# A change to a kernel

A Trainium2 kernel in raw Bass. Each change is traced through the code before it is run; then its result is given, and at the end why.

## The inputs

From the reference program:

~~~python
kernel_name = 'mk_xattn_ffn_d2_seqx_r4_8d9725'
~~~

The reference program's inputs, by name, type and shape:

~~~text
x: float32 [8, 512, 256]
ctx_1024: float32 [8, 512, 256]
mask_Bx1xSxS2_if1: int32 [8, 1, 512, 512]
L0_xattn_W_Q: float32 [16, 256, 64]
L0_xattn_W_K: float32 [16, 256, 64]
L0_xattn_W_V: float32 [16, 256, 64]
L0_xattn_W_O: float32 [16, 64, 256]
L0_xattn_b_Q: float32 [16, 64]
L0_xattn_b_K: float32 [16, 64]
L0_xattn_b_V: float32 [16, 64]
L0_xattn_b_O: float32 [256]
L0_ffn_rhs: float32 [256, 256]
L1_xattn_w_q: float32 [256, 256]
L1_xattn_w_k: float32 [256, 256]
L1_xattn_w_v: float32 [256, 256]
L1_xattn_w_o: float32 [256, 256]
L1_ffn_g1: float32 [256]
L1_ffn_g2: float32 [256]
L1_ffn_wq: float32 [256, 256]
L1_ffn_wk: float32 [256, 64]
L1_ffn_wv: float32 [256, 64]
L1_ffn_wo: float32 [256, 256]
L1_ffn_gate: float32 [256, 4]
L1_ffn_w1: float32 [4, 256, 768]
L1_ffn_w2: float32 [4, 768, 256]
L1_ffn_w3: float32 [4, 256, 768]
~~~

## The kernel

This version passes the check below. Parts that the changes do not touch are left out, as marked.

~~~python
from contextlib import ExitStack
import concourse.bass as bass
from concourse import mybir
F32 = mybir.dt.float32
F32R = mybir.dt.float32r
BF16 = mybir.dt.bfloat16
FP8 = mybir.dt.float8e4
U16 = mybir.dt.uint16
I32 = mybir.dt.int32
U32 = mybir.dt.uint32
ACT = mybir.ActivationFunctionType
ALU = mybir.AluOpType
AX = mybir.AxisListType.X
P = 128
B, S, D = 8, 512, 256
TT = S // P
# ... lines 17 to 23 left out
ROWS_AT = {3: 0, 2: 512, 0: 1024, 1: 1280}
ROW_SETS = ((0, 1), (2,), (3,))
COLS_AT = {0: 0, 1: 512, 3: 896, 2: 1024}
class Steps:
    def __init__(self, engine, sem, per_batch=0, batch=None, passed=None, offset=0):
        self.engine, self.sem, self.per, self.batch = engine, sem, per_batch, batch
# ... lines 30 to 33 left out
    def wait(self):
        base = 0 if self.batch is None else self.batch * self.per
        self.engine.wait_ge(self.sem, base + self.n)
        if self.batch is not None:
            self.engine.sem_inc(self.passed, 1)
    def end(self):
        assert self.batch is None or self.n == self.last, (self.n, self.last)
# ... lines 41 to 122 left out
def phase_l0_attention(nc, X, consts, wts_ld, x, ctx, W_Q, W_K, W_V, W_O, b_Q, b_K, b_V, b_O):
    ident, identb, identr, mask_qk = (consts[n] for n in ("ident", "identb", "identr", "mask_qk"))
    SLOTS = 4
    N, NPAIR = B * H, H // 2
# ... lines 127 to 129 left out
    with ExitStack() as stack:
# ... lines 131 to 133 left out
        ps = stack.enter_context(nc.psum_tensor("l0_ps", [P, 4096], F32))
        ROWS, TURNED, MISC, OUT = 0, 1536, 3072, 3584
        PROBS_AT = (0, 128, 384, 768)
# ... lines 137 to 154 left out
        zT = sb("zT", [P, NPAIR, S])
# ... lines 156 to 213 left out
        def _(sp):
# ... lines 215 to 231 left out
            def spread(to, rows, pair, src, signal):
                for m in (2 * pair, 2 * pair + 1):
                    sp.dma_start(to[rows, m % SLOTS, :].bitcast(F32), src[half_of(m), pair % 2, :].bitcast(F32)
                                 ).then_inc(signal[pair % 2], 16)
            load_ctx(1)
            for n, i, h in steps(-LEAD):
                pair = queries_in(n)
                if pair is not None:
# ... lines 240 to 242 left out
                    spread(Q1, slice(0, DH0), pair, Q_hi, q_put)
                    sp.wait_ge(q_lo, pair + 1)
                    spread(Q1, slice(DH0, P), pair, Q_lo, q_put)
                pair = keys_in(n)
                if pair is not None:
                    sp.wait_ge(k_hi, pair + 1)
                    spread(K1, slice(0, DH0), pair, K_hi, k_put)
                    spread(K1, slice(DH0, P), pair, K_hi, k_put)
# ... lines 251 to 257 left out
        def _(pool):
# ... lines 259 to 273 left out
            def add_bias(i, t):
                pool.wait_ge(xn_ready, i + 1)
                xt = rows_of(X, i, t)
                pool.tensor_tensor(xt, xt, bo[:, :], ALU.add).then_inc(bias_added, 1)
# ... lines 278 to 298 left out
        def _(dve):
# ... lines 300 to 375 left out
            def take_turned(n):
# ... lines 377 to 379 left out
                dve.tensor_copy(probs[:, n % SLOTS, 1024:CAUSAL], ps[:, TURNED + 1024:TURNED + CAUSAL]).then_inc(taken_2, 1)
# ... lines 381 to 408 left out
            def add_out(i, quad, half):
# ... lines 410 to 414 left out
                dve.tensor_tensor(xb, xb, ps[:, OUT:OUT + 512], ALU.add).then_inc(x_done, 1)
            dve.wait_ge(tables_ready, 3)
            for n, i, h in steps(-LEAD):
# ... lines 418 to 421 left out
                if queries_in(n) is not None:
# ... lines 423 to 428 left out
                if keys_in(n) is not None:
# ... lines 430 to 436 left out
        def _(act):
            def copy_x(i):
# ... lines 439 to 441 left out
                at = MISC if i == 0 else OUT
                act.activation(xnT[:, i % 2, :, :].rearrange("p c n -> p (c n)"), ps[:, at:at + S].bitcast(BF16),
                               ACT.Copy).then_inc(xnT_ready, 1)
            def copy_ctx(i):
# ... lines 446 to 449 left out
                act.activation(ctxT[:, i % 2, :, :].rearrange("p c n -> p (c n)"), ps[:, OUT:OUT + S].bitcast(BF16),
                               ACT.Copy).then_inc(ctxT_ready, 1)
            def take_v(i, u):
# ... lines 453 to 455 left out
                at = TURNED + 512 * (u % 2) if i == 0 else OUT
                act.activation(V[:, i % 2, u // 2, u % 2 * 512:(u % 2 + 1) * 512], ps[:, at:at + 512], ACT.Copy
                               ).then_inc(v_taken, 1)
            def exponent(n):
                if n >= 2:
                    act.wait_ge(turned_2, n - 1)
                for k, blocks in enumerate(SETS):
                    act.wait_ge(max_ready, ALL_SETS * n + k + 1)
                    for qt in blocks:
                        at, to, w = ROWS + ROWS_AT[qt], PROBS_AT[qt], (qt + 1) * P
                        act.activation(row_probs[:, n % 2, to:to + w], ps[:, at:at + w], ACT.Exp,
# ... lines 467 to 482 left out
            def take_turned(n):
# ... lines 484 to 486 left out
                act.activation(probs[:, n % SLOTS, 0:1024], ps[:, TURNED:TURNED + 1024], ACT.Copy
                               ).then_inc(taken_013, 1)
            def take_z(p):
# ... lines 490 to 492 left out
                act.activation(zT[:, p % NPAIR, :], ps[:, OUT:OUT + S], ACT.Identity,
# ... lines 494 to 509 left out
            for n, i, h in steps(-LEAD):
                if keys_in(n) is not None:
# ... lines 512 to 514 left out
                if queries_in(n) is not None:
# ... lines 516 to 518 left out
                if pair_of(n) is not None:
# ... lines 520 to 528 left out
        def _(pe):
            def turn_x(i):
                pe.wait_ge(xn_ready, i + 1)
                at = MISC if i == 0 else OUT
                transposed(pe, ps[:, at:at + S].bitcast(BF16), xnb, identb).then_inc(turned_x, 1)
            def turn_ctx(i):
                pe.wait_ge(ctxb_ready, i + 1)
                transposed(pe, ps[:, OUT:OUT + S].bitcast(BF16), ctxb, identb).then_inc(turned_ctx, 1)
            def project_v(i, u):
                t, half = u // 2, u % 2
                at = TURNED + 512 * (u % 2) if i == 0 else OUT
# ... lines 540 to 584 left out
            def turn_probs(n):
# ... lines 586 to 590 left out
                for kbs, signal in (((0, 1, 3), turned_013), ((2,), turned_2)):
                    for kb in kbs:
                        for qt in range(kb, TT):
                            to, at = TURNED + COLS_AT[kb] + (qt - kb) * P, PROBS_AT[qt] + kb * P
                            mm = pe.transpose(ps[:, to:to + P], row_probs[:, n % 2, at:at + P], ident[:, :])
                    mm.then_inc(signal, 1)
            def weigh_v(p):
# ... lines 598 to 602 left out
                for kb in range(TT):
                    for e in range(2):
                        m = 2 * p + e
                        mm = pe.matmul(ps[e * DH0:(e + 1) * DH0, OUT + kb * P:OUT + S],
# ... lines 607 to 610 left out
            def project_out(i, quad, half):
                pe.wait_ge(z_ready, NPAIR * i + QUAD * (quad + 1))
                for p in range(QUAD * quad, QUAD * (quad + 1)):
                    for t in (0, 1):
                        q0 = (2 * half + t) * P
                        mm = pe.matmul(ps[:, OUT + t * D:OUT + (t + 1) * D], zT[:, p, q0:q0 + P], wo[:, p, :],
# ... lines 617 to 630 left out
            for n, i, h in steps(-LEAD):
                if keys_in(n) is not None:
# ... lines 633 to 635 left out
                if queries_in(n) is not None:
                    project_q(queries_in(n))
                for place in (FIRST, SECOND):
                    if place == SECOND and is_head(n):
                        turn_probs(n)
                    if place == FIRST and pair_of(n) is not None:
# ... lines 642 to 667 left out
GROUPS = H1 // GROUP
# ... lines 669 to 673 left out
PAIRS = H1 // 2
NP, NG = B * PAIRS, B * GROUPS
STACK_LD = 12 * 16
PACKED = GROUPS // 2
class PairHeads:
    def __init__(self, nc, stack, sem, causal, kv_heads, parts, wo):
        self.nc, self.sem, self.causal, self.kv_heads = nc, sem, causal, kv_heads
        self.parts, self.wo = parts, wo
        def sb(name, shape, dt=F32):
            return stack.enter_context(nc.sbuf_tensor(sem.phase + "_" + name, shape, dt))
        self.ps = stack.enter_context(nc.psum_tensor(sem.phase + "_ps", [P, 4096], F32))
        self.TURNED, self.OUT = 6 * BANK, 7 * BANK
        self.row_w = [(qt + 1) * P if causal else S for qt in range(TT)]
        self.first_q = [kb * P if causal else 0 for kb in range(TT)]
        if causal:
            self.cols_of, self.rows_of = [(0,), (1, 3), (2,)], [(3,), (2,), (1, 0)]
            self.probs_at, self.width = [0, 512, 1024, 896], CAUSAL
            self.turn_at, self.project_at, self.take_at = 1, (0, 1), (0, 0)
            self.weigh_at = {(0, 2): (0,), (1, 0): (1,), (1, 2): (2, 3)}
        else:
            self.cols_of, self.rows_of = [(0,), (1,), (2,), (3,)], [(0,), (1,), (2,), (3,)]
            self.probs_at, self.width = [0, 512, 1024, 1536], TT * S
            self.turn_at, self.project_at, self.take_at = 2, (1, 3), (1, 1)
            self.weigh_at = {(0, 1): (0,), (0, 3): (1,), (1, 0): (2,), (1, 1): (3,)}
        self.STAGES = len(self.cols_of)
        self.STEPS = NP + PAIRS + 2 + causal
        self.kv_group = kv_heads // GROUPS
        self.kv_slots = PAIRS if kv_heads == H1 else kv_heads
        self.units = [("rows", n, s) for n in range(2) for s in range(self.STAGES)]
        for n in range(NP):
            for s in range(self.STAGES):
                self.units += [("cols", n, s)] + ([("rows", n + 2, s)] if n + 2 < NP else [])
        self.unit = {u: k for k, u in enumerate(self.units)}
        self.QS = sb("QS", [P, PAIRS, S], F32R)
        self.KS = sb("KS", [P, self.kv_slots, S], F32R)
        self.QF = sb("QF", [P, 2, S], F32R)
        self.maxes = sb("maxes", [P, 3, (TT - 1) * (HALF + 1) + P], F32R)
        self.probs = sb("probs", [P, 4, 2, self.width])
        self.V = sb("V", [P, GROUPS, TT, self.kv_group, 2 * DH1])
        self.z_raw, self.sums = sb("z_raw", [P, S]), sb("sums", [P, S])
        self.z_odd, self.zT = sb("z_odd", [P, S]), sb("zT", [P, 2, PACKED, S])
        self.queries_set, self.keys_set = sem("queries_set"), sem("keys_set")
        self.stack_ld = [sem(f"stack_ld_{g}") for g in range(GROUPS)]
        self.v_ld = [sem(f"v_ld_{g}") for g in range(GROUPS)]
        self.rows_psum, self.row_max = sem("rows_psum"), sem("row_max")
        self.max_psum, self.max_taken = sem("max_psum"), sem("max_taken")
        self.cols_psum, self.probs_ready = sem("cols_psum"), sem("probs_ready")
        self.weighed, self.z_taken, self.sums_spread = sem("weighed"), sem("z_taken"), sem("sums_spread")
        self.log_ready, self.recip_ready = sem("log_ready"), sem("recip_ready")
        self.odd_ready, self.z_ready = sem("odd_ready"), sem("z_ready")
        self.out_psum, self.x_added = sem("out_psum"), sem("x_added")
    def maxima_after(self, n, s):
        return TT * n + sum(len(qts) for qts in self.rows_of[:s + 1])
    def probs_after(self, n, s):
        return self.STAGES * n + s + 1
    def at(self, kind, n, s):
        return 2 * BANK * (self.unit[kind, n, s] % 3)
# ... lines 731 to 736 stand in the diff
        g = n // 2 - 1 if n % 2 == 0 else (n - 1) // 2 - 1
        return g if 0 <= g < NG else None
    def group_taken_in(self, n):
        parity, _ = self.take_at
        g = (n - 3 - (1 - parity)) // 2
        return g if n % 2 == parity and 0 <= g < NG else None
    def clear_rows(self, eng, tile, g, value, signal, done=None):
        per = tile.shape[1] // GROUPS
        for e in range(2):
            eng.memset(tile[e * HALF:e * HALF + DH1, per * g:per * (g + 1), :].bitcast(F32), value).then_inc(signal, 1)
            if done is not None:
                eng.wait_ge(signal, done + e + 1)
    def set_queries(self, dve):
        self.clear_rows(dve, self.QS, 0, 0.0, self.queries_set)
    def set_keys(self, pool):
        self.clear_rows(pool, self.KS, 0, 1.0, self.keys_set, 0)
        pool.memset(self.maxes[:, :, :].bitcast(F32), 0.0).then_inc(self.keys_set, 1)
        pool.wait_ge(self.keys_set, 3)
        for g in range(1, GROUPS):
            self.clear_rows(pool, self.KS, g, 1.0, self.keys_set, self.set_before(g - 1))
            self.clear_rows(pool, self.QS, g, 0.0, self.keys_set, self.set_before(g - 1) + 2)
    def set_before(self, g):
        return 3 + 4 * g
    def load_group(self, sp, i, g, kinds=("q", "k")):
        if i:
            sp.wait_ge(self.cols_psum, self.probs_after(PAIRS * (i - 1) + 2 * g + 1, self.STAGES - 1))
        for to, what, per, order in (
                (self.QS, "q", 2, (0, 0, 1)), (self.KS, "k", 2 if self.kv_slots == PAIRS else 1, (0, 1, 0))):
            if what not in kinds:
                continue
            for e in range(2):
                for r, part in enumerate(order):
                    dst = to[e * HALF + (r + 1) * DH1:e * HALF + (r + 2) * DH1, :, :].bitcast(F32)
                    if per == 2:
                        rows = self.parts[what][i, part, 4 * g * DH1:4 * (g + 1) * DH1, :]
                        sp.dma_start(dst[:, 2 * g:2 * g + 2, :],
                                     rows.rearrange("(h e d) n -> e d h n", e=2, d=DH1)[e]
                                     ).then_inc(self.stack_ld[g], 16)
                    else:
                        sp.dma_start(dst[:, g, :], self.parts[what][i, part, g * DH1:(g + 1) * DH1, :]
                                     ).then_inc(self.stack_ld[g], 16)
    def load_values(self, sp, i, g):
        if i:
            sp.wait_ge(self.weighed, TT * (GROUPS * (i - 1) + g + 1))
        sp.dma_start(self.V[:, g, :, :, :].rearrange("p t h e -> p (t h e)"), self.parts["v"][i, g]
                     ).then_inc(self.v_ld[g], 16)
    def pe_program(self, pe, identb, identr, neg_ident, halves=None, masks=None, masks_ld=None,
                   wo_ld=None):
        ps = self.ps
        def keys_of(n):
            return (n % PAIRS) * self.kv_slots // PAIRS
        def wait_for_unit(kind, n, s):
            k = self.unit[kind, n, s]
            if k >= 3:
                was, m, r = self.units[k - 3]
                if was == "rows":
                    pe.wait_ge(self.row_max, self.maxima_after(m, r))
                else:
                    pe.wait_ge(self.probs_ready, self.probs_after(m, r))
        def score_rows(n, s):
            i, p, qts = n // PAIRS, n % PAIRS, self.rows_of[s]
# ... lines 798 to 804 left out
            to = self.at("rows", n, s)
            for qt in qts:
                w, off = self.row_w[qt], 2 * P * (qt != qts[0])
                for e in range(2):
                    half = slice(e * HALF, (e + 1) * HALF)
                    mm = pe.matmul(ps[:, to + e * BANK + off:to + e * BANK + off + w],
                                   self.QS[half, p, qt * P:(qt + 1) * P], self.KS[half, keys_of(n), 0:w],
                                   start=(qt == qts[0]), stop=not (masks or halves))
            if halves:
                pick, cut = halves
                for part in range(2):
                    for e in range(2):
                        half, diagonal = slice(e * HALF, (e + 1) * HALF), to + e * BANK + self.row_w[qts[0]] - P
                        mm = pe.matmul(ps[:, diagonal:diagonal + len(qts) * P].rearrange("p (b m) -> p b m", m=P),
                                       pick[half, part, :],
                                       cut[half, part, :].unsqueeze(1).to_broadcast([HALF, len(qts), P]),
                                       start=False, stop=(part == 1))
            if masks:
                for e in range(2):
                    mm = pe.matmul(ps[:, to + e * BANK:to + e * BANK + S], identb[:, :],
                                   masks[0][:, i % 2, qts[0], :], start=False, stop=True)
            mm.then_inc(self.rows_psum, 1)
        def turn_max(n):
            pe.matmul(ps[:, self.TURNED:self.TURNED + S], neg_ident[:, :], self.QS[:, n % PAIRS, :],
                      start=True, stop=False)
            pe.wait_ge(self.row_max, TT * (n + 1))
            for qt in range(TT):
                at, rows = qt * (HALF + 1), HALF + 1 if qt < TT - 1 else P
                mm = pe.matmul(ps[0:rows, self.TURNED + qt * P:self.TURNED + (qt + 1) * P],
                               self.maxes[:, n % 3, at:at + rows], identr[:, :], start=False, stop=(qt == TT - 1))
            mm.then_inc(self.max_psum, 1)
        def score_cols(n, s):
            if s == 0:
                pe.wait_ge(self.max_taken, n + 1)
            wait_for_unit("cols", n, s)
            to, kbs = self.at("cols", n, s), self.cols_of[s]
            for kb in kbs:
                q0, off = self.first_q[kb], self.probs_at[kb] - self.probs_at[kbs[0]]
                for e in range(2):
                    half = slice(e * HALF, (e + 1) * HALF)
                    mm = pe.matmul(ps[:, to + e * BANK + off:to + e * BANK + off + S - q0],
                                   self.KS[half, keys_of(n), kb * P:(kb + 1) * P], self.QF[half, n % 2, q0:S],
                                   start=(kb == kbs[0]), stop=not (masks or halves))
            if halves:
                pick, cut = halves
                for part in range(2):
                    for e in range(2):
                        half = slice(e * HALF, (e + 1) * HALF)
                        blocks = ps[:, to + e * BANK:to + (e + 1) * BANK].rearrange("p (b m) -> p b m", m=P)
                        mm = pe.matmul(blocks[:, 0:3 * len(kbs) - 2:3, :], cut[half, part, :],
                                       pick[half, part, :].unsqueeze(1).to_broadcast([HALF, len(kbs), P]),
                                       start=False, stop=(part == 1))
            if masks:
                for e in range(2):
                    mm = pe.matmul(ps[:, to + e * BANK:to + e * BANK + S], identb[:, :],
                                   masks[1][:, n // PAIRS % 2, kbs[0], :], start=False, stop=True)
            mm.then_inc(self.cols_psum, 1)
        def weigh(g, kb, n):
            if kb == 0:
                pe.wait_ge(self.probs_ready, self.probs_after(2 * g + 1, self.STAGES - 1))
# ... lines 865 to 872 stand in the diff
                               self.V[:, g % GROUPS, kb, j % self.kv_group, :],
                               self.probs[:, (2 * g + j // 2) % 4, j % 2, to:to + S - q0],
                               start=(kb == 0), stop=(kb == TT - 1))
            mm.then_inc(self.weighed, 1)
        def project_out(n):
            i, t = self.projection_at(n)
# ... lines 879 to 889 stand in the diff
        pe.wait_ge(self.keys_set, 3)
        for n in range(2):
            for s in range(self.STAGES):
                score_rows(n, s)
            if n == 0:
                turn_max(0)
        for n in range(self.STEPS):
            g = self.group_weighed_in(n)
            for s in range(self.STAGES):
                if n < NP:
                    score_cols(n, s)
                if n + 2 < NP:
                    score_rows(n + 2, s)
                if s == self.turn_at and n + 1 < NP:
                    turn_max(n + 1)
                if g is not None:
                    for kb in self.weigh_at.get((n % 2, s), ()):
                        weigh(g, kb, n)
                if self.project_at == (n % 2, s) and self.projection_at(n):
                    project_out(n)
    def dve_program(self, dve, add):
        ps = self.ps
        def row_max(n, s):
            if s == 0 and n >= 3:
                dve.wait_ge(self.max_psum, n - 2)
            dve.wait_ge(self.rows_psum, self.STAGES * n + s + 1)
            to, qts = self.at("rows", n, s), self.rows_of[s]
            for qt in qts:
                off, slot = 2 * P * (qt != qts[0]), qt * (HALF + 1)
                dve.tensor_reduce(self.maxes[:, n % 3, slot:slot + HALF + 1:HALF],
                                  ps[:, to:to + 2 * BANK].rearrange("p (e m) -> p e m", e=2
                                                                    )[:, :, off:off + self.row_w[qt]],
                                  AX, ALU.max).then_inc(self.row_max, 1)
        def take(g):
            dve.wait_ge(self.weighed, TT * (g + 1))
            if g:
                dve.wait_ge(self.z_ready, g)
            dve.tensor_copy(self.z_raw[:, :], ps[:, self.OUT:self.OUT + S]).then_inc(self.z_taken, 1)
        def spread(g):
            dve.wait_ge(self.z_taken, g + 1)
            dve.stream_shuffle(self.sums[:, :], self.z_raw[:, :], [DH1 * (1 - g % 2)] * 32
                               ).then_inc(self.sums_spread, 1)
        dve.wait_ge(self.keys_set, 3)
        for n in range(2):
            for s in range(self.STAGES):
                row_max(n, s)
        for n in range(self.STEPS + 1):
            g = self.group_taken_in(n)
            for s in range(self.STAGES):
                if n + 2 < NP:
# ... lines 940 to 950 stand in the diff
        def take_max(n):
            act.wait_ge(self.max_psum, n + 1)
            act.activation(self.QF[:, n % 2, :], ps[:, self.TURNED:self.TURNED + S], ACT.Copy, scale=-1.0
                           ).then_inc(self.max_taken, 1)
        def exponent(n, s):
            act.wait_ge(self.cols_psum, self.probs_after(n, s))
            if s == 0 and n >= 4:
                act.wait_ge(self.weighed, TT * ((n - 4) // 2 + 1))
            at, kbs = self.at("cols", n, s), self.cols_of[s]
            to, w = self.probs_at[kbs[0]], sum(S - self.first_q[kb] for kb in kbs)
            act.activation(self.probs[:, n % 4, :, to:to + w],
                           ps[:, at:at + 2 * BANK].rearrange("p (e m) -> p e m", e=2)[:, :, 0:w], ACT.Exp,
                           scale=DH1 ** -0.5).then_inc(self.probs_ready, 1)
        def invert_sums(g):
            act.wait_ge(self.sums_spread, g + 1)
            act.activation(self.sums[:, :], self.sums[:, :], ACT.Ln).then_inc(self.log_ready, 1)
            act.wait_ge(self.log_ready, g + 1)
            act.activation(self.sums[:, :], self.sums[:, :], ACT.Exp, scale=-1.0, bias=keep[:, g % 2:g % 2 + 1]
                           ).then_inc(self.recip_ready, 1)
        take_max(0)
        for n in range(NP + 3):
            for s in range(self.STAGES):
                if n < NP:
                    exponent(n, s)
                if s == self.turn_at and n + 1 < NP:
                    take_max(n + 1)
                if n >= 4 and n % 2 == 0 and s == (2 if self.causal else 1):
                    invert_sums(n // 2 - 2)
    def scale_z(self, pool, g):
        i = g // GROUPS
        to = self.zT[:, i % 2, g % GROUPS // 2, :]
        pool.wait_ge(self.recip_ready, g + 1)
        if g % 2 == 0:
            if i >= 2:
                pool.wait_ge(self.out_psum, TT * (i - 1))
            pool.tensor_tensor(to, self.z_raw[:, :], self.sums[:, :], ALU.mult).then_inc(self.z_ready, 1)
        else:
            pool.tensor_tensor(self.z_odd[:, :], self.z_raw[:, :], self.sums[:, :], ALU.mult
                               ).then_inc(self.odd_ready, 1)
            pool.wait_ge(self.odd_ready, g // 2 + 1)
            pool.wait_ge(self.z_ready, g)
            pool.tensor_tensor(to, to, self.z_odd[:, :], ALU.add).then_inc(self.z_ready, 1)
class Norm:
    def __init__(self, nc, stack, sem, name, eps, ahead=False):
        def sb(what, shape, dt=F32):
            return stack.enter_context(nc.sbuf_tensor(f"{sem.phase}_{name}_{what}", shape, dt))
        self.nth, self.eps = sem.nth, eps
        self.stats = sb("stats", [P, TT, 6])
        self.mean_var = sb("mean_var", [P, TT, 2])
        self.var_eps, self.rstd, self.square = sb("var_eps", [P, TT]), sb("rstd", [P, TT]), sb("square", [P, TT])
        self.stats_taken = sem(name + "_stats_taken", TT)
        self.var_ready, self.rstd_ready = sem(name + "_var_ready", TT), sem(name + "_rstd_ready", 1)
        self.pool_steps, self.scaled = sem(name + "_pool_steps", 1), sem(name + "_scaled", TT, ahead=ahead)
        self.square_steps = sem(name + "_square_steps", 2)
    def statistics(self, dve, i, passed, src):
# ... lines 1006 to 1035 left out
def phase_ffn_l1_projections(nc, X, consts, mask_ld, ctx, mask, rhs, w_q, w_k, w_v, w_o, woT, parts, masks,
# ... lines 1037 to 1039 left out
    with ExitStack() as stack:
# ... lines 1041 to 1044 left out
        ps = stack.enter_context(nc.psum_tensor("kv_ps", [P, 4096], F32))
# ... lines 1046 to 1079 left out
        CTX, QUANT, FFN, KEYS, VALUES, MASK = 0, 0, (512, 3072), 1024, 2048, 3584
        QUERIES, TURNED = KEYS, VALUES
# ... lines 1082 to 1089 left out
        def _(sp):
# ... lines 1091 to 1105 left out
            def body(j, i, has_next):
# ... lines 1107 to 1124 left out
                if j is not None:
# ... lines 1126 to 1135 left out
        def _(pool):
# ... lines 1137 to 1143 left out
            def body(j, i, has_next):
# ... lines 1145 to 1148 left out
                if j is not None:
# ... lines 1150 to 1178 left out
        def _(pe):
# ... lines 1180 to 1210 left out
            def turn_x(j):
                pe.wait_ge(q_norm.scaled, nth(j, q_norm.scaled, TT))
                pe.wait_ge(v_ready, nth(j, v_ready, 1))
                transposed(pe, ps[:, TURNED:TURNED + DC * S], q_xn, ident).then_inc(x_turned, 1)
# ... lines 1215 to 1222 left out
            def body(j, i, has_next):
# ... lines 1224 to 1230 left out
                for m in range(DC):
                    if j is not None:
# ... lines 1233 to 1238 left out
                if j is not None:
# ... lines 1240 to 1243 left out
                if j is not None:
# ... lines 1245 to 1264 left out
        def _(act):
# ... lines 1266 to 1273 left out
            def copy_x(j):
                act.wait_ge(x_turned, nth(j, x_turned, 1))
                act.wait_ge(q_proj, nth(j, q_proj, 0))
                act.activation(q_xT[:, :], ps[:, TURNED:TURNED + DC * S], ACT.Copy).then_inc(xT_ready, 1)
# ... lines 1278 to 1283 left out
            def body(j, i, has_next):
# ... lines 1285 to 1292 left out
                if j is not None:
# ... lines 1294 to 1297 left out
                if j is not None:
# ... lines 1299 to 1310 left out
        def _(dve):
# ... lines 1312 to 1358 left out
            def body(j, i, has_next):
# ... lines 1360 to 1362 left out
                def x_rows(t, n=1):
                    return rows_of(X, 0, t, n) if j is None else rows_of(X, j, TT + t, n)
                norm.scale(dve, i, nt, x_rows)
                if j is not None:
# ... lines 1367 to 1392 left out
                if j is not None:
# ... lines 1394 to 1408 left out
            scale_x(B - 1)
            low_queries(B - 1)
            dve.wait_ge(q_lo_ready, DC * (B + 1))
            setup(dve.tensor_reduce(lowest[:, :], lowest_of[:, :], AX, ALU.min))
            setup.wait()
            dve.sem_inc(steps_ps, 1)
            dve.wait_ge(lowest_turned, 1)
            setup(dve.tensor_reduce(lowest_row[:, :], ps[0:1, KEYS:KEYS + P], AX, ALU.min))
            setup.wait()
            setup(dve.tensor_scalar(any_masked[:, :], lowest_row[:, :], 0.0, None, ALU.is_lt))
            setup.wait()
def phase_l1_attention(nc, X, consts, woT, parts, masks, any_masked):
    identb, identr, neg_ident = (consts[n] for n in ("identb", "identr", "neg_ident"))
    with ExitStack() as stack:
        sem = Signals(nc, stack, "l1")
        heads = PairHeads(nc, stack, sem, causal=False, kv_heads=H1, parts=parts, wo=woT)
        mask_rows, mask_cols = (stack.enter_context(nc.sbuf_tensor("l1_" + n, [P, 2, TT, S], BF16))
                                for n in ("mask_rows", "mask_cols"))
        masks_ld = sem("masks_ld")
        stack.callback(sem.clear)
        block = stack.enter_context(nc.Block())
        @block.sync
        def _(sp):
            def load_masks(i):
                if i >= 2:
                    sp.wait_ge(heads.row_max, TT * PAIRS * (i - 1))
                    sp.wait_ge(heads.probs_ready, heads.STAGES * PAIRS * (i - 1))
                for n, dst in enumerate((mask_rows, mask_cols)):
                    sp.dma_start(dst[:, i % 2, :, :].rearrange("p t n -> p (t n)"), masks[i, n]).then_inc(masks_ld, 16)
            for i in range(B):
                for g in range(GROUPS):
                    heads.load_group(sp, i, g, ("q",) if i == 0 and g == 0 else ("q", "k"))
                    if g == 0:
                        load_masks(i)
                    heads.load_values(sp, i, g)
        @block.gpsimd
        def _(pool):
            heads.set_keys(pool)
            for g in range(NG):
                heads.scale_z(pool, g)
        @block.tensor
        def _(pe):
            masks_there = pe.value_load(any_masked[0:1, 0:1], min_val=0, max_val=1)
            with pe.If(masks_there > 0):
                heads.pe_program(pe, identb, identr, neg_ident, masks=(mask_rows, mask_cols), masks_ld=masks_ld)
            with pe.If(masks_there < 1):
                heads.pe_program(pe, identb, identr, neg_ident)
        @block.scalar
        def _(act):
            heads.load_group(act, 0, 0, ("k",))
            act.preload_act_table_set("natural_log_exp_and_others")
            heads.act_program(act, consts["keep"])
        @block.vector
        def _(dve):
            heads.set_queries(dve)
# ... lines 1464 to 1470 stand in the diff
    KV = 4
    KW = KV * DH1
    with ExitStack() as stack:
        def sb(name, shape, dt=F32):
            return stack.enter_context(nc.sbuf_tensor("rp_" + name, shape, dt))
        sem = Signals(nc, stack, "rp")
        nth = sem.nth
        ps = stack.enter_context(nc.psum_tensor("rp_ps", [P, 4096], F32))
        norm_a, norm_b = Norm(nc, stack, sem, "a", LN_EPS), Norm(nc, stack, sem, "b", RMS_EPS)
        wq, wq_turned = sb("wq", [P, DC, D]), sb("wq_turned", [P, DC, D])
        wk, wk_turned, wv = sb("wk", [P, DC, KW]), sb("wk_turned", [P, DC, KW]), sb("wv", [P, DC, KW])
        gain = sb("gain", [P, DC])
        cos_t, sin_t = sb("cos", [P, DC * S]), sb("sin", [P, DC * S])
        minus_half = sb("minus_half", [P, TT])
        xn, xT = sb("xn", [P, TT * D]), sb("xT", [P, DC * S])
        q_cos, q_sin = sb("q_cos", [P, DC * S]), sb("q_sin", [P, DC * S])
        k_cos, k_sin = sb("k_cos", [P, S]), sb("k_sin", [P, S])
        q_hi, q_lo = sb("q_hi", [P, DC * S], F32R), sb("q_lo", [P, DC * S], F32R)
        k_hi, k_lo = sb("k_hi", [P, S], F32R), sb("k_lo", [P, S], F32R)
        V = sb("V", [P, GROUPS, TT, 1, 2 * DH1])
        built, wts_ld, wts_ready, passed = sem("built"), sem("wts_ld"), sem("wts_ready"), sem("passed")
        x_turned, xT_ready = sem("x_turned", 1), sem("xT_ready", 1)
        proj = sem("proj", 3)
        k_made, q_made = sem("k_made", 2), sem("q_made", 2)
        k_ready, q_ready = sem("k_ready", 1, ahead=True), sem("q_ready", 1, ahead=True)
        v_ready = sem("v_ready", 1, ahead=True)
        hi_ready, lo_ready = sem("hi_ready", 2), sem("lo_ready", 2, ahead=True)
        written = sem("written", 5 * 16, ahead=True)
        QUERIES, KEYS, TURNED = 0, 2048, 3072
        VALUES = TURNED
        N_LD = 4 + 2 * DC
        stack.callback(sem.clear)
        block = stack.enter_context(nc.Block())
        @block.sync
        def _(sp):
            for w, dst in ((w_q, wq), (w_k, wk), (w_v, wv)):
                sp.dma_start(dst[:, :, :], w.rearrange("(c p) n -> p c n", p=P)).then_inc(wts_ld, 16)
            with nc.allow_non_contiguous_dma(reason="256 gains, once"):
                sp.dma_start(gain[:, :], g1.rearrange("(c p) -> p c", p=P)).then_inc(wts_ld, 16)
            for c in range(DC):
                sp.dma_start(cos_t[:, c * S:(c + 1) * S], cos).then_inc(wts_ld, 16)
                sp.dma_start(sin_t[:, c * S:(c + 1) * S], sin).then_inc(wts_ld, 16)
            sem.start(sp, written)
            with sp.Fori(0, B) as i:
                sp.wait_ge(hi_ready, nth(i, hi_ready, 1))
                sp.sem_inc(passed, 1)
                sp.wait_ge(lo_ready, nth(i, lo_ready, 1))
                sp.sem_inc(passed, 1)
                for n, part in enumerate((k_hi, k_lo)):
                    sp.dma_start(parts["k"][bass.ds(i, 1), n].rearrange("o p n -> p (o n)"),
                                 part[0:KW, :].bitcast(F32)).then_inc(written, 16)
                for n, (part, ready) in enumerate(((q_hi, hi_ready), (q_lo, lo_ready))):
                    sp.wait_ge(ready, nth(i, ready, 2))
                    sp.sem_inc(passed, 1)
                    sp.dma_start(parts["q"][bass.ds(i, 1), n].rearrange("o (c p) n -> p (o c) n", p=P),
# ... lines 1526 to 1540 left out
        def _(pe):
            pe.wait_ge(wts_ld, 16 * N_LD)
            pe.wait_ge(wts_ready, 1)
            with pe.Fori(0, B) as i:
                pe.wait_ge(norm_b.scaled, nth(i, norm_b.scaled, TT))
                pe.wait_ge(v_ready, nth(i, v_ready, 0))
                transposed(pe, ps[:, TURNED:TURNED + DC * S], xn, ident).then_inc(x_turned, 1)
# ... lines 1548 to 1569 left out
        def _(act):
# ... lines 1571 to 1573 left out
            def copy_x(i):
                act.wait_ge(x_turned, nth(i, x_turned, 1))
                for c in range(DC):
                    ins = act.activation(xT[:, c * S:(c + 1) * S], ps[:, TURNED + c * S:TURNED + (c + 1) * S],
# ... lines 1578 to 1643 left out
def phase_self_attention(nc, X, XP, norm, consts, out, w_o, parts):
    identb, identr, neg_ident, pick, cut = (consts[n] for n in ("identb", "identr", "neg_ident", "pick", "cut"))
    with ExitStack() as stack:
        sem = Signals(nc, stack, "sa")
        wo = stack.enter_context(nc.sbuf_tensor("sa_wo", [P, PACKED, D], F32))
        heads = PairHeads(nc, stack, sem, causal=True, kv_heads=4, parts=parts, wo=wo)
# ... lines 1650 to 1656 left out
        @block.sync
        def _(sp):
            def write_out(i):
                sp.wait_ge(sums_made, TT * (i + 1))
                sp.dma_start(out[i].rearrange("(t p) d -> p t d", p=P),
                             rows_of(X, i, 0, TT).rearrange("p (t d) -> p t d", t=TT)).then_inc(written, 16)
            for i in range(B):
                for g in range(GROUPS):
                    heads.load_group(sp, i, g, ("q",) if i == 0 and g == 0 else ("q", "k"))
                    if g == 0 and i >= 3:
                        write_out(i - 3)
                    heads.load_values(sp, i, g)
                if i == 0:
                    for h in range(H1):
                        at = 32 * (h % GROUP) + DH1 * (h // GROUP % 2)
                        sp.dma_start(wo[at:at + DH1, h // GROUP // 2, :], w_o[h * DH1:(h + 1) * DH1, :]).then_inc(wts_ld, 16)
            for i in range(B - 3, B):
                write_out(i)
            sp.wait_ge(written, 16 * B)
        @block.gpsimd
        def _(pool):
            pool.memset(norm.minus_half[:, :], -0.5).then_inc(half_set, 1)
            heads.set_keys(pool)
            pool.wait_ge(half_set, 1)
            def add_both(i, t, nth_sum):
                pool.wait_ge(heads.x_added, nth_sum)
                xt = rows_of(X, i, t)
                pool.tensor_tensor(xt, xt, rows_of(XP, i, t), ALU.add).then_inc(sums_made, 1)
            for n in range(heads.STEPS):
                g = n // 2 - 2
                if heads.projection_at(n):
                    add_both(*heads.projection_at(n), heads.projected_before(n + 1))
                if n % 2 == 0 and 0 <= g < NG:
                    heads.scale_z(pool, g)
                if heads.projection_at(n - 1):
                    i, t = heads.projection_at(n - 1)
                    if i >= 1 and t == 1:
                        norm.root(pool, i - 1, var_ready, TT * i, square_steps, 3 * (i - 1), rstd_ready)
                    if i >= 1 and t == 2:
                        pool.wait_ge(rstd_ready, i)
                        pool.wait_ge(sums_made, TT * i)
                        for k in range(TT * (i - 1), TT * i):
                            norm.scale(pool, XP, k, scaled)
            pool.wait_ge(scaled, NORMED)
        @block.tensor
        def _(pe):
            heads.pe_program(pe, identb, identr, neg_ident, halves=(pick, cut), wo_ld=wts_ld)
        @block.scalar
        def _(act):
            heads.load_group(act, 0, 0, ("k",))
            act.preload_act_table_set("natural_log_exp_and_others")
            heads.act_program(act, consts["keep"])
        @block.vector
        def _(dve):
            heads.set_queries(dve)
# ... lines 1712 to 1718 stand in the diff
                    dve.bn_aggr(norm.mean_var[:, k - 2, :], norm.stats[:, k - 2, :]).then_inc(var_ready, 1)
                if 0 <= k - 1 < NORMED:
                    dve.wait_ge(heads.x_added, k)
                    dve.bn_stats(norm.stats[:, k - 1, :], XP[:, (k - 1) * D:k * D]).then_inc(stats_taken, 1)
            heads.dve_program(dve, add)
class TokenNorm:
    def __init__(self, nc, stack):
        def sb(name, shape):
            return stack.enter_context(nc.sbuf_tensor("tn_" + name, shape, F32))
        G = B * TT
        self.stats, self.mean_var = sb("stats", [P, G, 6]), sb("mean_var", [P, G, 2])
        self.square, self.rstd, self.minus_half = sb("square", [P, G]), sb("rstd", [P, G]), sb("minus_half", [P, G])
    def root(self, pool, i, var_ready, vars_before, steps, steps_before, rstd_ready):
        at = slice(TT * i, TT * (i + 1))
        mean, var, square = self.mean_var[:, at, 0], self.mean_var[:, at, 1], self.square[:, at]
        pool.wait_ge(var_ready, vars_before)
        pool.tensor_tensor(square, mean, mean, ALU.mult).then_inc(steps, 1)
        pool.wait_ge(steps, steps_before + 1)
        pool.tensor_tensor(square, square, var, ALU.add).then_inc(steps, 1)
        pool.wait_ge(steps, steps_before + 2)
        pool.tensor_scalar(square, square, RMS_EPS, None, ALU.add).then_inc(steps, 1)
        pool.wait_ge(steps, steps_before + 3)
        pool.tensor_tensor(self.rstd[:, at], square, self.minus_half[:, at], ALU.pow).then_inc(rstd_ready, 1)
    def scale(self, engine, XP, g, scaled):
        row = XP[:, g * D:(g + 1) * D]
        engine.tensor_scalar(row, row, self.rstd[:, g:g + 1], None, ALU.mult).then_inc(scaled, 1)
class Routing:
    ROWS, HALF = 512, 256
    RT = ROWS // P
    WHOLE = 2 * B * S // ROWS
    SLOT_TILES = WHOLE + 3
    COLS = WHOLE * RT + 3 * HALF // P
    ORDER = [WHOLE, *range(WHOLE // 2), WHOLE + 1, *range(WHOLE // 2, WHOLE), WHOLE + 2]
    @classmethod
    def tiles_of(cls, j):
        return cls.RT if cls.ORDER[j] < cls.WHOLE else cls.HALF // P
    @classmethod
    def column_of(cls, j):
        k = cls.ORDER[j]
        return cls.RT * k if k < cls.WHOLE else cls.RT * cls.WHOLE + (k - cls.WHOLE) * cls.HALF // P
    @classmethod
    def tiles_before(cls, j):
        return sum(cls.tiles_of(i) for i in range(j))
    @classmethod
    def tiles_like(cls, j):
        return sum(cls.tiles_of(i) for i in range(j % 2, j + 1, 2))
    def __init__(self, nc, stack, sem, ps, free):
        def sb(name, shape, dt=F32):
            return stack.enter_context(nc.sbuf_tensor("rt_" + name, shape, dt))
        self.nc, self.sem, self.ps = nc, sem, ps
        G, E = self.G, self.E = B * TT, 4
        self.xT = free.rearrange("p (b n) -> p b n", b=2)
        self.logits, self.less_max, self.expo = (sb(n, [P, G, E]) for n in ("logits", "less_max", "expo"))
        self.beaten, self.better = sb("beaten", [P, G, E]), sb("better", [P, G, E, E])
        self.top, self.den, self.den_inv = (sb(n, [P, G]) for n in ("top", "den", "den_inv"))
        self.chosen, self.share, self.comb = (sb(n, [P, G, E]) for n in ("chosen", "share", "comb"))
        self.chosenb = sb("chosenb", [P, G, E], BF16)
        self.before, self.all = sb("before", [P, P], BF16), sb("all", [P, P], BF16)
# ... lines 1777 to 2035 left out
def phase_experts(nc, X, XP, norm, consts, row_ld, sum_ld, sum_out, rows, out, g2, gate, w1, w2, w3):
# ... lines 2037 to 2041 left out
    RT, ROWS = Routing.RT, Routing.ROWS
    tiles_of, column_of, tiles_before, tiles_like = Routing.tiles_of, Routing.column_of, Routing.tiles_before, Routing.tiles_like
    AHEAD, LAG = 5, 2
    with ExitStack() as stack:
# ... lines 2046 to 2048 left out
        ps = stack.enter_context(nc.psum_tensor("ex_ps", [P, 4096], F32))
        A, GB, OUT, TURN = 0, 1024, 2048, 3072
# ... lines 2051 to 2142 left out
        def _(pe):
# ... lines 2144 to 2158 left out
            def up(m):
# ... lines 2160 to 2164 left out
                for at, base in ((512, GB), (0, A)):
# ... lines 2166 to 2169 left out
                    for k, (w, x, c) in enumerate(passes):
                        if n == 0 and base == GB and w is w_hi:
                            part = x_hi_ready if x is x_hi else x_lo_ready
# ... lines 2173 to 2176 left out
            def down(m):
# ... lines 2178 to 2183 left out
                for t in range(tiles_of(j)):
                    for k, (hh, w) in enumerate(((h_hi, w_hi), (h_hi, w_lo), (h_lo, w_hi))):
                        mm = pe.matmul(ps[:, OUT + t * D:OUT + (t + 1) * D], hh[:, m % (LAG + 1), t * P:(t + 1) * P],
# ... lines 2187 to 2236 left out
        def _(dve):
# ... lines 2238 to 2268 left out
            def add_tile(j):
# ... lines 2270 to 2272 left out
                for t in range(tiles_of(j)):
                    dve.scalar_tensor_tensor(out=acc[:, t, :], in0=ps[:, OUT + t * D:OUT + (t + 1) * D],
# ... lines 2275 to 2340 left out
def xattn_ffn_twice(nc, a, out):
    rows = nc.dram_tensor("rows", (B * S, D + 4), F32, kind="Internal").ap()
    with ExitStack() as stack:
# ... lines 2344 to 2348 left out
        with nc.sbuf_tensor("X", [P, B * TT * D], F32) as X:
            phase_l0_attention(nc, X, consts, pool_ld[0], a["x"], a["ctx_1024"], *(
                a["L0_xattn_" + n] for n in ("W_Q", "W_K", "W_V", "W_O", "b_Q", "b_K", "b_V", "b_O")))
            with (nc.sbuf_tensor("neg_ident", [P, P], F32R) as neg_ident, nc.sbuf_tensor("pick", [P, 2, P], BF16) as pick,
# ... lines 2353 to 2356 left out
                with (nc.sbuf_tensor("woT", [P, PACKED, D], F32) as woT,
# ... lines 2358 to 2397 left out
~~~

## The check

Each version is built for the chip and then run in the instruction-level simulator with its race detector on. The run must end, and the outputs must be finite and agree with the reference within bounds. A version can fail by a data race, a semaphore race, a deadlock, NaN or inf, wrong values, a read of memory that it has not written, or a refusal by the build. The simulator fills memory that was never written with NaN and refuses most reads of bytes that still belong to an earlier tile. The race detector takes semaphore waits and drains, with what follows from them, as order. Queue order serves between TensorE's matmuls and transposes, except in the row-tile case below; on another engine it does not order a compute instruction's write after an earlier compute instruction's read, whatever the distance. It also counts as data races, when nothing orders them, two engines on one PSUM bank and 32-partition quadrant, reads included; two matmuls from different row tiles of one tiling mode into one bank and quadrant; and two Pool instructions in which different Q7 cores both read or both write the same 16 partitions, the cores being counted from each operand's start partition. A wait on an engine's compute instruction covers its earlier compute instructions. Most reads of SBUF or PSUM bytes last written under another tensor's name are refused, padding included.

## Change 1, to the kernel above

~~~diff
--- before.py
+++ after.py
@@ -731,6 +731,9 @@
     def projection_at(self, n):
         m = n - (PAIRS + 3 + self.causal)
         return (m // PAIRS, m % PAIRS // 2) if m >= 0 and m % 2 == 0 and m // PAIRS < B else None
+    def out_at(self, k):
+        in_step = 2 * k + PAIRS + 3 + self.causal
+        return self.OUT if in_step < NP else (self.TURNED, 0)[in_step % 4 // 2]
     def projected_before(self, n):
         return sum(self.projection_at(k) is not None for k in range(n))
     def group_weighed_in(self, n):
@@ -865,8 +868,9 @@
                 pe.wait_ge(self.v_ld[g % GROUPS], 16 * (g // GROUPS + 1))
                 if g:
                     pe.wait_ge(self.z_taken, g)
-                if self.projected_before(n + self.causal):
-                    pe.wait_ge(self.x_added, self.projected_before(n + self.causal))
+                in_out = self.projected_before(min(n + self.causal, NP))
+                if in_out:
+                    pe.wait_ge(self.x_added, in_out)
             q0, to = self.first_q[kb], self.probs_at[kb]
             for j in range(GROUP):
                 mm = pe.matmul(ps[32 * j:32 * j + 32, self.OUT + q0:self.OUT + S],
@@ -879,11 +883,19 @@
             if wo_ld and (i, t) == (0, 0):
                 pe.wait_ge(wo_ld, 16 * H1)
             pe.wait_ge(self.z_ready, GROUPS * (i + 1))
-            pe.wait_ge(self.z_taken, min((n - 1 - self.causal) // 2, NG))
-            if self.projected_before(n):
-                pe.wait_ge(self.x_added, self.projected_before(n))
+            k = TT * i + t
+            to = self.out_at(k)
+            if to == self.OUT:
+                pe.wait_ge(self.z_taken, min((n - 1 - self.causal) // 2, NG))
+                if k:
+                    pe.wait_ge(self.x_added, k)
+            else:
+                pe.wait_ge(self.max_taken, NP)
+                if to != self.TURNED:
+                    pe.wait_ge(self.probs_ready, self.STAGES * NP)
+                pe.wait_ge(self.x_added, k - 1)
             for g in range(PACKED):
-                mm = pe.matmul(ps[:, self.OUT:self.OUT + D], self.zT[:, i % 2, g, t * P:(t + 1) * P],
+                mm = pe.matmul(ps[:, to:to + D], self.zT[:, i % 2, g, t * P:(t + 1) * P],
                                self.wo[:, g, :], start=(g == 0), stop=(g == PACKED - 1))
             mm.then_inc(self.out_psum, 1)
         pe.wait_ge(self.queries_set, 2)
@@ -940,11 +952,14 @@
                     row_max(n + 2, s)
                 if not self.causal and s == 0 and n and self.projection_at(n - 1):
                     add(*self.projection_at(n - 1), self.projected_before(n))
+                early = self.causal and n >= NP
+                if g is not None and early and s == self.take_at[1] + 1:
+                    spread(g)
                 if self.causal and s == 1 and self.projection_at(n):
                     add(*self.projection_at(n), self.projected_before(n + 1))
                 if g is not None and s == self.take_at[1]:
                     take(g)
-                if g is not None and s == self.take_at[1] + 1:
+                if g is not None and not early and s == self.take_at[1] + 1:
                     spread(g)
     def act_program(self, act, keep):
         ps = self.ps
@@ -1464,7 +1479,7 @@
             def add(i, t, nth_out):
                 dve.wait_ge(heads.out_psum, nth_out)
                 xt = rows_of(X, i, t)
-                dve.tensor_tensor(xt, xt, heads.ps[:, heads.OUT:heads.OUT + D], ALU.add).then_inc(heads.x_added, 1)
+                dve.tensor_tensor(xt, xt, heads.ps[:, heads.out_at(nth_out - 1):heads.out_at(nth_out - 1) + D], ALU.add).then_inc(heads.x_added, 1)
             heads.dve_program(dve, add)
 def phase_rotary_projections(nc, X, XP, consts, cos, sin, g1, w_q, w_k, w_v, parts):
     ident = consts["ident"]
@@ -1712,7 +1727,7 @@
             def add(i, t, nth_out):
                 dve.wait_ge(heads.out_psum, nth_out)
                 yt = rows_of(XP, i, t)
-                dve.tensor_tensor(yt, yt, heads.ps[:, heads.OUT:heads.OUT + D], ALU.add).then_inc(heads.x_added, 1)
+                dve.tensor_tensor(yt, yt, heads.ps[:, heads.out_at(nth_out - 1):heads.out_at(nth_out - 1) + D], ALU.add).then_inc(heads.x_added, 1)
                 k = TT * i + t
                 if 0 <= k - 2 < NORMED:
                     dve.wait_ge(stats_taken, k - 1)
~~~

### Trace

1. The diff, hunk by hunk.
 - New `out_at(k)`: gives the PSUM column for projection k, one of `OUT`, `TURNED` or 0.
 - `weigh`: the `x_added` wait is capped at `projected_before(min(n + self.causal, NP))`.
 - `project_out`: writes at `to`. Its waits are on `z_taken` and `x_added` for `OUT`, else on `max_taken`, `probs_ready` and `x_added >= k - 1`.
 - `dve_program`: for causal steps `n >= NP`, `spread(g)` moves ahead of `add`.
 - The two `add` functions (l1, sa) read `heads.out_at(nth_out - 1)`.

2. Constants. `QS` rows run to `(r+2)*DH1` for r=2, that is 4·DH1 = HALF = 64, so DH1=16 and H1=16. Then PAIRS=8, GROUPS=4, NP=64, NG=32 and TT=4. Banks are 512 fp32 wide: units cycle over columns 0, 1024 and 2048 (banks 0 to 5), `TURNED` is bank 6 and `OUT` is bank 7. STEPS is 74 plain, 75 causal.

3. Does k in `project_out` agree with k in `add`? `projection_at(n)` has m = 2k, i = k//4 and t = k%4, so `TT * i + t` = k. In l1, `add(*self.projection_at(n - 1), self.projected_before(n))` gives nth_out = k+1. In sa, `projected_before(n + 1)` also gives k+1. Hence `nth_out - 1` = k in both, and `out_at` returns the same column to writer and reader.

4. Values of `out_at`.
 - Plain: in_step = 2k+11. k=0 gives 11 and k=26 gives 63, both `OUT`. k=27 gives 65 (65%4//2 = 0), `TURNED`. k=28 gives 67, column 0; 29 `TURNED`, 30 column 0, 31 (73) `TURNED`.
 - Causal: in_step = 2k+12. k=25 gives 62, `OUT`. k=26 gives 64, `TURNED`; 27 gives column 0; 31 (74) gives column 0.
 - The two columns strictly alternate. Each takes 256 fp32 columns, within one bank, and `start=(g == 0)` opens a fresh group. The simulator's name rule is met, because the tensor is still `ps`.

5. Could bank 6 still be in use at the first `TURNED` projection? Its other writer is `turn_max` on TensorE and its reader is `take_max` on ScalarE. `pe.wait_ge(self.max_taken, NP)` needs 64 increments; `take_max(0)` plus n+1 up to 63 makes exactly 64. The last one is the read of `turn_max(63)`. Thus no earlier reader remains, and the total is reachable.

6. Could bank 0 still be read by somebody? Column units are read by `exponent`, with STAGES·NP increments of `probs_ready` (256 plain, 192 causal). The wait asks for precisely that total. Row units are read by `row_max` on VectorE, which `probs_ready` does not name directly. However, TensorE itself has passed `pe.wait_ge(self.row_max, TT * (n + 1))` in `turn_max(63)`, value 256, which is every row maximum. Both readers are closed. Earlier score writes to bank 0 are 64-row matmuls whose results those readers waited for, so the full-array projection meets none in flight.

7. Does `x_added >= k - 1` protect the alternation? Projection k reuses the column of k-2, and the add of k-2 is increment number k-1. For plain k=29, the wait of 28 covers adds 0 to 27, k=27 among them. For causal k=31, it waits for 30, covering k=29. Only VectorE increments `x_added`, in order. VectorE may still be reading projection k-1, but in the other bank: bank 6 against bank 0. The Trainium skill's PSUM page counts collisions by bank and quadrant, so distinct banks are clear.

8. `OUT` projections: the old count `projected_before(n)` at the projection's own step equals k, so `if k: wait x_added >= k` is the same wait. `z_taken` stays there. In the tail that wait is gone; the tail no longer writes bank 7, so it needs none. zT data still comes through `z_ready >= GROUPS*(i+1)`.

9. Does the capped wait in `weigh` let a matmul into bank 7 while an add reads it? The last group, g=31, starts at n=64. Causal: min(65, 64)=64 and `projected_before(64)` = 26, covering k=0 to 25, all the `OUT` projections. Plain: 64 gives 27, k=0 to 26, again all of them. A middle trip, causal n=30: min(31, 64)=31, counting steps 12 to 30, ten projections, as before. k=26 (causal) was issued at n=64, s=1, before kb 0 at s=2, but it sits in bank 6. `z_taken >= g` guards the previous take. Nothing is lost.

10. `spread` moved ahead. Causal `take_at` is (0, 0): g=(n-4)/2, so n=64 takes 30 and n=66 takes 31. Does spread precede its take? `take(g)` is at s=0 and spread at s=1, so the take is already issued, and `dve.wait_ge(self.z_taken, g + 1)` orders the copy before the shuffle. Overwriting `sums` is covered by take's `z_ready >= g`, which follows Pool's multiply of group g-1. `not early` prevents a second spread. Plain heads keep the old order, since `early` is false.

11. Is there a cycle in the causal tail?
 - n=64: `take(30)` needs weighed 124 and z_ready 30 (Pool step 62, whose add_both needs x_added 26, an add at VectorE step 62). Then spread 30 and add 26. Projection 26 needs z_ready 28, max_taken 64, x_added 25: all earlier.
 - Pool 64 needs x_added 27, then recip 31 from ScalarE n=64 after spread 30.
 - n=66: weigh(31) needs x_added 26 and z_taken 31, both reached. take(31) needs weighed 128 and z_ready 31. Add 27 needs projection 27: z_ready 28, probs_ready 192, x_added 26.
 - n=68: projection 28 needs z_ready 32: Pool 66 after x_added 28 and recip 32 (ScalarE n=66, in range(67)). All reachable.

12. The plain tail: k=26 at n=63 needs z_taken 31, from take(30) at VectorE n=63. weigh(31) needs x_added 27, added at VectorE n=64, s=0. k=27 at n=65 needs z_ready 28 and x_added 26. k=28 at n=67 needs z_ready 32, which follows take(31) at n=65 and invert_sums(31) at n=66. The last add comes at n=74, inside `range(self.STEPS + 1)`. No cycle appears.

13. Neighbours. The overwriting of zT is still held by Pool's `out_psum >= TT*(i-1)`. Each add reads one PSUM and one SBUF tensor, which is legal on VectorE. bn_stats and Pool's add_both keep their `x_added` counts. V and probs reuse still hang on `weighed`.

14. Weighing: the riskiest new access is the projection into column 0, whose bank had two kinds of reader. `probs_ready >= STAGES*NP`, with the `row_max` wait of `turn_max(63)`, closes it, and `x_added >= k - 1` closes its reuse. No fault has been found; the forecast is that the version passes.

Verdict before the run: it passes the check (chance of passing: 93 in 100).

### Result

The version passed the check.

## Why change 1 passed

A near version failed with a data race:

~~~text
PsumBankConflict: PSUM bank conflict (core 0): PE WRITE(l1_ps) and the earlier DVE READ(l1_ps) both use PSUM bank 6, partitions 0-31, and nothing orders them: the earlier instruction is DVE instruction #2286 and engine PE is only synchronized with DVE instructions through #2285.
Prior Instruction I-23727 : DVE TensorTensor wait:S[l1_out_psum]>=28 out=[dt.float32@X_set+6912:[[8192, 128], [1, 256]]] in=[dt.float32@X_set+6912:[[8192, 128], [1, 256]], dt.float32@l1_ps_set+3328:[[4096, 128], [1, 256]]] op=AluOpType.add  update:S[l1_x_added]++1
[cut]
~~~

From that version to this one:

~~~diff
--- before.py
+++ after.py
@@ -734,5 +734,5 @@
     def out_at(self, k):
         in_step = 2 * k + PAIRS + 3 + self.causal
-        return self.OUT if in_step < NP else self.TURNED + D * (k % 2)
+        return self.OUT if in_step < NP else (self.TURNED, 0)[in_step % 4 // 2]
     def projected_before(self, n):
         return sum(self.projection_at(k) is not None for k in range(n))
@@ -892,4 +892,6 @@
             else:
                 pe.wait_ge(self.max_taken, NP)
+                if to != self.TURNED:
+                    pe.wait_ge(self.probs_ready, self.STAGES * NP)
                 pe.wait_ge(self.x_added, k - 1)
             for g in range(PACKED):
~~~

The easiest place to break is the tail, where projection k's only wait on the adds is `pe.wait_ge(self.x_added, k - 1)`, so the add of k-1 may still be reading PSUM. By the message's rule, and the skill page on PSUM, two engines must not touch one bank and quadrant unordered, even at disjoint columns.

`(self.TURNED, 0)[in_step % 4 // 2]` keeps it right. Plain k=27 gets bank 6, k=28 bank 0, k=29 bank 6. The add still open is in the other bank, and the wait covers the last add in the reused one. Bank 0's earlier readers are closed by `pe.wait_ge(self.probs_ready, self.STAGES * NP)` and by `turn_max(63)`, which already waited for `row_max` 256.

The near version used `self.TURNED + D * (k % 2)`. Its message shows the add with `wait:S[l1_out_psum]>=28`, that is k=27, reading from column 3328 = 3072 + 256, in bank 6. The cut PE write is likely projection k=28 at column 3072, also bank 6; its `x_added` wait of 27 covers only adds 0 to 26. That PE was synchronized through #2285 likely comes from `z_ready` 32, which follows the shuffle of group 31.

On a chip. No chip run of this version is shown, and a pass in the simulator leaves that open.

The trace in hindsight. Step 7 decided it: the wait of k-1 leaves one add open, and that add lies in the other bank. Steps 5 and 6 close the earlier readers of banks 6 and 0.

Step 6 is false in one detail: "Earlier score writes to bank 0 are 64-row matmuls". In the masked l1 branch, `identb[:, :]` times `masks[0][:, i % 2, qts[0], :]` spans 128 rows. The conclusion stands, since the readers wait on `rows_psum` and `cols_psum`, raised after those matmuls.

Step 11 lists weigh(31) under n=66; `group_weighed_in` gives it to n=64 and 65, as step 9 has it, and the order argued there still holds. The other counts recompute correctly, among them 26 and 27 early projections and the `probs_ready` totals 192 and 256. Step 2 infers DH1, HALF and GROUP, whose definitions are left out. The pass settles the tail's cycle question for the simulator; a run of the other mask branch is not shown.

To carry over. When a PSUM result is double-buffered so that a write may overlap the previous result's read by another engine, check that the two buffers lie in different banks or different 32-partition quadrants, not just different columns, and that every earlier reader of each newly used bank and quadrant is waited for.
